# A change to a kernel

A Trainium2 kernel in raw Bass. Each change is traced through the code before it is run; then its result is given, and at the end why.

## The inputs

From the reference program:

~~~python
kernel_name = 'mk_flamingo_gated_d1_seqx_r4_0a0707'
~~~

The reference program's inputs, by name, type and shape:

~~~text
x: float32 [4, 1024, 256]
ctx_768: float32 [4, 154, 192]
mask_BxS2_bk0: bool [4, 154]
g_xattn: float32 [1]
g_ffn: float32 [1]
L0_xattn_W_q: float32 [256, 512]
L0_xattn_W_k: float32 [192, 512]
L0_xattn_W_v: float32 [192, 512]
L0_xattn_W_o: float32 [512, 256]
L0_xattn_b_o: float32 [256]
L0_ffn_gate_w: float32 [32, 256]
L0_ffn_e_bias: float32 [32]
L0_ffn_up_w: float32 [32, 128, 256]
L0_ffn_down_w: float32 [32, 256, 128]
L0_ffn_shared_up_w: float32 [512, 256]
L0_ffn_shared_down_w: float32 [256, 512]
~~~

## The kernel

This version passes the check below. Parts that the changes do not touch are left out, as marked.

~~~python
from contextlib import ExitStack
import concourse.bass as bass
from concourse import mybir
F32 = mybir.dt.float32
BF16 = mybir.dt.bfloat16
I32 = mybir.dt.int32
U32 = mybir.dt.uint32
U8 = mybir.dt.uint8
ALU = mybir.AluOpType
ACT = mybir.ActivationFunctionType
AX_X = mybir.AxisListType.X
P = 128
EPS = 1e-5
BIG = 3.0e38
RSQRT_MAGIC = 1597463007.0
ROUTED_SCALE = 2.5
N_TOK, D = 4096, 256
NB, J = 4, 154
NH, DH, INNER = 8, 64, 512
KC, MC = D // P, INNER // P
NE, NG, GE, TOPG, TOPK = 32, 8, 4, 4, 6
NT = N_TOK // P
TB = 4
NBLK = NT // TB
HJ = NH * J
NCH = -(-HJ // P)
BANK_H = (3, 3, 2)
BANK_0 = (0, 3, 6)
REGION = N_TOK + P
N_TILES = 224
N_PAIRS = N_TILES // 2
DUMMY = NE * REGION
WIN = P + 2 * J + P
MAP_A, MAP_U = KC * HJ, NCH * D
MAP = MAP_A + MAP_U
EARLY_1 = 19
AV = [(m, c) for m in range(MC) for c in range(NCH) if c * P < (2 * m + 2) * J and (c + 1) * P > 2 * m * J]
C_EYE, C_IOTA, C_BASE, C_TRI, C_CUM, C_TILE, C_EXP, C_SEG, C_PAD, C_DST = 0, 128, 160, 192, 320, 448, 672, 673, 674, 675
C_ALL = C_DST + TB * TOPK
R_ID, R_W, R_TO, R_BASE, ROW = D, D + TOPK, D + 2 * TOPK, D + 3 * TOPK, D + 3 * TOPK + 2
EARLY_2 = 29
GAP = 6
NSEG = 4
ROW_0 = DUMMY - TOPK * N_TOK
SEG_END = (12, 20, 28, NT)
DONE = [-(-((TOPK * P * t + NE * (P - 1)) // P) // 2) for t in SEG_END[:-1]]
PART_LOAD = {56: 0, 58: 1, 60: 2, 62: 3, 64: 4, 66: 5, 68: 6, 70: 7, 72: 8, 74: 9, 76: 10, 78: 11,
             81: 12, 84: 13, 87: 14, 90: 15, 93: 16, 96: 17, 98: 18, 100: 19, 104: 20, 106: 21, 108: 22, 110: 23}
N_EARLY, N_LAST = len(PART_LOAD), NT - SEG_END[2]
SHARED_STEP = {2 + 6 * i: i for i in range(8 * (NBLK - GAP))}
def flamingo_block(nc, x, ctx_t, mask, g_xattn, g_ffn, w_q, w_k, w_v, w_o, b_o, gate_t, e_bias,
                   w_sh, w_moe, consts, out):
    x_tiles = x.rearrange("(t p) d -> p t d", p=P)
    out_tiles = out.rearrange("(t p) d -> t p d", p=P)
    rows = nc.dram_tensor("routed_rows", [DUMMY + NE * P + P, ROW], F32, kind="Internal").ap()
    parts = nc.dram_tensor("token_parts", [TOPK * N_TOK + N_TILES * P, D], F32, kind="Internal").ap()
    part_tiles = parts[0:TOPK * N_TOK, :].rearrange("(t p k) d -> t p (k d)", p=P, k=TOPK)
    with ExitStack() as ctx:
        def sb(name, shape, dt):
            return ctx.enter_context(nc.sbuf_tensor(name, shape, dt))
        def sem(name):
            return ctx.enter_context(nc.semaphore(name))
        ps = ctx.enter_context(nc.psum_tensor("ps", [P, 8, 512], F32))
        x_all = sb("x_all", [P, NT, D], F32)
        big = sb("big", [P, NB * MAP], F32)
        maps_a = [big[:, b * MAP:b * MAP + MAP_A].rearrange("p (c n) -> p c n", c=KC) for b in range(NB)]
        maps_u = [big[:, b * MAP + MAP_A:(b + 1) * MAP].rearrange("p (c n) -> p c n", c=NCH) for b in range(NB)]
# ... lines 68 to 80 left out
        bias_e = sb("bias_e", [P, NE], F32)
        bias_o = sb("bias_o", [P, D], F32)
        gates = sb("gates", [P, 2], F32)
        tanh_g = sb("tanh_g", [P, 2], F32)
        tri_bf = sb("tri_bf", [P, P], BF16)
        ones_bf = sb("ones_bf", [P, P], BF16)
        pad_row = sb("pad_row", [P, ROW], F32)
        st1 = sb("st1", [P, 4, 6], F32)
        mv1 = sb("mv1", [P, NT, 2], F32)
        rstd1 = sb("rstd1", [P, NT], F32)
        nwt = sb("nwt", [P, 3, NT], F32)
        st2 = sb("st2", [P, 6], F32)
        mv2 = sb("mv2", [P, TB, 2], F32)
        rstd2 = sb("rstd2", [P, TB], F32)
        x_n1 = sb("x_n1", [P, 2, D], F32)
        x1t = sb("x1t", [P, KC, P], F32)
        x_n2 = sb("x_n2", [P, 8, ROW], F32)
        mid = sb("mid", [P, 12 * ROW + 2 * 1024], F32)
        ring = mid[:, 0:12 * ROW].rearrange("p (r j d) -> p r j d", r=6, j=2)
        hid = sb("hid", [P, 2, 4, TB * P], F32)
        h_late = hid[:, 1, :, :]
        h_odd = big[:, NE * 512:NE * 512 + 4 * TB * P].rearrange("p (s n) -> p s n", s=4)
        h_shared = [h_late, h_odd] * 3 + [h_late] * 2
        x_n2b = big[:, NE * 512 + 4 * TB * P:NE * 512 + 4 * TB * P + TB * ROW].rearrange("p (t d) -> p t d", t=TB)
        hid_0 = hid[:, 0, :, :].rearrange("p s n -> p (s n)")
        att = sb("att", [P, 3 * NCH * P], F32)
        prob = att[:, 0:2 * NCH * P].rearrange("p (r n) -> p r n", r=2)
        prob_t = att[:, 2 * NCH * P:3 * NCH * P]
        xt = att[:, 0:1024].rearrange("p (r n) -> p r n", r=2)
        h_tok = att[:, 1024:1536].rearrange("p (r n) -> p r n", r=2)
# ... lines 111 to 114 left out
        y_sb = hid[:, 0, :, :]
        sums = big[:, 0:N_LAST * TOPK * D].rearrange("p (r k d) -> p r k d", r=N_LAST, k=TOPK)
        parts_sb = [a.rearrange("p (k d) -> p k d", k=TOPK) for a in (
            big[:, NE * 512:NE * 512 + TOPK * D], big[:, NE * 512 + TOPK * D:NE * 512 + 2 * TOPK * D],
# ... lines 119 to 166 left out
        wk, wv, wq, wo = [flat[:, i * 1024:(i + 1) * 1024].rearrange("p (c n) -> p c n", c=n)
                          for i, n in enumerate((2, 2, MC, MC))]
        ctx_s = prob_t[:, 0:2 * NB * J].rearrange("p (c n) -> p c n", c=2)
        k_pad = prob[:, :, 0:HJ].rearrange("p b (h j) -> p b h j", h=NH)
# ... lines 171 to 184 left out
        s_mp = sem("map_psum")
        s_ma = sem("map_saved_by_act")
        s_mv = sem("map_saved_by_dve")
# ... lines 188 to 196 left out
        s_pt = sem("prob_t")
        s_av = sem("attn_out_psum")
        s_x1 = sem("residual_ready")
# ... lines 200 to 238 left out
        s_pp = sem("parts_psum")
        s_fin = sem("tile_finished")
        s_st = sem("output_stored")
        def normed(t):
            return x_n2[:, t % 8, :] if t < NT - TB else x_n2b[:, t % TB, :]
        def normed_blk(b):
            return x_n2[:, TB * (b % 2):TB * (b % 2) + TB, :] if b < NBLK - 1 else x_n2b
        block = ctx.enter_context(nc.Block())
        def map_groups():
            for b in range(NB):
                if b == 0:
                    for m in range(MC):
                        yield "k", 0, m
                    for m in range(MC):
                        yield "v", 0, m
                for n in range(6):
                    yield "a", b, n
                if b == 1:
                    for m in range(MC):
                        yield "k", 1, m
                for n in range(5):
                    yield "u", b, n
                if b == 1:
                    for m in range(MC):
                        yield "v", 1, m
        groups = list(map_groups())
        first_of = {}
        last_of = {}
        for g, (kind, b, n) in enumerate(groups):
            first_of.setdefault((kind, b), g)
            last_of[kind, b] = g
        def saved(eng, g):
            return (g + 2) // 2 if eng == 0 else (g + 1) // 2
        @block.sync
        def _(sp):
            for dst, src in ((wk, w_k), (ctx_s, ctx_t), (wv, w_v)):
                sp.dma_start(dst, src).then_inc(s_wk, 16)
            for dst, src in ((wq, w_q), (wo, w_o)):
                sp.dma_start(dst, src).then_inc(s_wq, 16)
            for i in range(4):
                sp.dma_start(x_all[:, 8 * i:8 * i + 8, :], x_tiles[:, 8 * i:8 * i + 8, :]).then_inc(s_x[i], 16)
            sp.dma_start(w_shared[:], w_sh).then_inc(s_sh, 16)
            sp.wait_ge(s_ready, 1)
            sp.dma_start(rows[DUMMY:DUMMY + NE * P, :].rearrange("(t p) d -> p t d", p=P),
                         pad_row[:].unsqueeze(1).broadcast_to([P, NE, ROW])).then_inc(s_zf, 16)
            for i, (a, b, tiles) in enumerate(((0, EARLY_1, 16), (EARLY_1, EARLY_2, 24), (EARLY_2, NE, 32))):
                sp.wait_ge(s_av, tiles)
                sp.dma_start(w_exp[:, a:b, :], w_moe[:, a:b, :]).then_inc(s_we[i], 16)
            sp.wait_ge(s_end, 1)
            regs = [[sp.alloc_register(f"sp_row_{i}_{j}") for j in range(4)] for i in range(4)]
            for q in range(NE // 4):
                sp.load(regs[q % 4], end_i[0:1, 4 * q:4 * q + 4])
                for j in range(4):
                    at = sp.snap(regs[q % 4][j], min_val=0, max_val=DUMMY)
                    sp.dma_start(rows[bass.ds(at, P), :], pad_row[:]).then_inc(s_zf, 16)
            for i in range(2):
                sp.wait_ge(s_sca[i], 16 * 24 * 4)
            sp.wait_ge(s_zf, 16 * (NE + 1))
            sp.wait_ge(s_row, 1)
            sp.wait_ge(s_up, 4 * 5)
            def load_rows(p):
                if p % 2 == 0:
                    sp.load(regs[p // 2 % 4], row_i[0:1, 2 * p:2 * p + 4])
                if p >= 6:
                    sp.wait_ge(s_xtp, p - 5)
                    sp.wait_ge(s_pick, (p - 6) // 2 + 1)
                for j in range(2):
                    at = sp.snap(regs[p // 2 % 4][p % 2 * 2 + j], min_val=0, max_val=DUMMY + NE * P)
                    sp.dma_start(ring[:, p % 6, j, :], rows[bass.ds(at, P), :]).then_inc(s_ld[p % 6], 16)
            for p in range(N_PAIRS):
                load_rows(p)
            sp.wait_ge(s_edn, N_PAIRS)
            for i in range(4):
                sp.wait_ge(s_ys[i], 32 * (N_PAIRS // 4))
            for i in range(N_LAST):
                sp.dma_start(sums[:, i, :, :].rearrange("p k d -> p (k d)"), part_tiles[NT - N_LAST + i]).then_inc(s_pl2[i], 16)
            sp.wait_ge(s_st, 16 * NT)
        @block.gpsimd
        def _(pool):
            nc.gpsimd.memset(v_pad[:, :, :, :], 0.0)
            nc.gpsimd.memset(prob[:, :, :], 0.0)
            nc.gpsimd.memset(pad_row[:], 0.0)
            nc.gpsimd.memset(x_n2[:, :, R_BASE:ROW], 0.0)
            nc.gpsimd.memset(skip_m[:], 0.0)
            nc.gpsimd.memset(run[:], 0.0)
            nc.gpsimd.memset(x_n1[:, :, 0:1], 1.0)
            nc.gpsimd.memset(ones_bf[:], 1.0).then_inc(s_clr, 1)
            pool.wait_ge(s_mask, 1)
            pool.wait_ge(s_ready, 1)
            for b in range(NB):
                pool.wait_ge(s_ma, saved(0, last_of["a", b]))
                pool.wait_ge(s_mv, saved(1, last_of["a", b]))
                nc.gpsimd.tensor_copy(maps_a[b][0:1, 0, :].rearrange("p (h j) -> p h j", h=NH),
                                      mask_f[:, b:b + 1, :].broadcast_to([1, NH, J]))
                pool.wait_ge((s_ma, s_mv)[first_of["u", b] % 2], saved(first_of["u", b] % 2, first_of["u", b]))
                nc.gpsimd.tensor_tensor(maps_u[b][:, 0, :], maps_u[b][:, 0, :], bias_o[:], ALU.add)
                nc.gpsimd.tensor_tensor(maps_u[b][0:J - P, 1, :], maps_u[b][0:J - P, 1, :], bias_o[0:J - P, :],
                                        ALU.add).then_inc(s_mfix, 1)
            def normalise(T):
                pool.wait_ge(s_rs, T + 1)
                p3 = prob[:, T % 2, 0:HJ].rearrange("p (h j) -> p h j", h=NH)
                nc.gpsimd.tensor_tensor(p3, p3, rsum[:, T % 2, :].unsqueeze(2).broadcast_to([P, NH, J]),
                                        ALU.mult).then_inc(s_pn, 1)
            def scatter(t):
                b = t // TB
                pool.wait_ge(s_slot, b + 1)
                for k in range(TOPK):
                    nc.gpsimd.indirect_dma_start(
                        rows, bass.IndirectOffsetOnAxis(ap=slots[:, t, k:k + 1], axis=0), normed(t), None
                    ).then_inc(s_sca[b % 2], 16)
            for T in range(NT + 10):
                if T >= 10:
                    scatter(T - 10)
                if T < NT:
                    normalise(T)
            for p in range(N_PAIRS):
                pool.wait_ge(s_ey[p % 2], p // 2 + 1)
                for j in range(2):
                    nc.gpsimd.indirect_dma_start(
                        parts, bass.IndirectOffsetOnAxis(ap=place[:, p // 2 % 4, p % 2 * 2 + j:p % 2 * 2 + j + 1], axis=0),
                        y_sb[:, p % 4, j * D:(j + 1) * D], None).then_inc(s_ys[p % 4], 16)
        @block.scalar
        def _(act):
            A = nc.scalar
# ... lines 363 to 366 left out
            act.dma_start(bias_e[:], e_bias.partition_broadcast(P)).then_inc(s_const, 16)
            act.dma_start(gate_w[:], gate_t).then_inc(s_const, 16)
            act.dma_start(mask_u8, mask.rearrange("(a b) j -> a b j", a=1)).then_inc(s_mrow, 16)
            act.wait_ge(s_const, 16 * 6)
            A.activation(tanh_g[:], gates[:], ACT.Tanh).then_inc(s_tanh, 1)
            act.drain()
            for g, (kind, b, n) in enumerate(groups):
                if g % 2:
                    continue
                bank = g % 8
                act.wait_ge(s_mp, g + 1)
                if kind == "a":
                    c, q = n // 3, n % 3
                    size = BANK_H[q] * J
                    at = BANK_0[q] * J
                    A.activation(maps_a[b][:, c, at:at + size], ps[:, bank, 0:size], ACT.Copy, scale=DH ** -0.5).then_inc(s_ma, 1)
                elif kind == "u":
                    A.activation(maps_u[b][:, 2 * n:2 * n + 2, :].rearrange("p c n -> p (c n)"), ps[:, bank, :],
                                 ACT.Copy, scale=tanh_g[:, 0:1]).then_inc(s_ma, 1)
                else:
                    if b == 1:
                        act.wait_ge(s_mp, last_of["a" if kind == "k" else "u", 1] + 1)
                    for i in range(2):
                        r = slice(i * DH, (i + 1) * DH)
                        src = ps[r, bank, 0:2 * J].rearrange("p (b j) -> p b j", b=2)
                        dst = k_pad[r, :, 2 * n + i, :] if kind == "k" else v_pad[r, :, n, P + i * J:P + (i + 1) * J]
                        ins = A.activation(dst, src, ACT.Copy)
                    ins.then_inc(s_ma, 1)
            def exps(T, q):
                act.wait_ge(s_max, 3 * T + q + 1)
                if q == 0 and T >= 2:
                    act.wait_ge(s_ptp, 3 * T - 3)
                for i in range(BANK_H[q]):
                    h = BANK_0[q] + i
                    ins = A.activation(prob[:, T % 2, h * J:(h + 1) * J], ps[:, q, i * J:(i + 1) * J], ACT.Exp,
                                       bias=nmax[:, T % 2, h:h + 1], accum_out=esum[:, T % 2, h:h + 1])
                ins.then_inc(s_exp, 1)
            def save_x1t(T):
                act.wait_ge(s_x1p, T + 1)
                A.activation(x1t[:, :, :].rearrange("p c n -> p (c n)"), ps[:, 6, 0:256], ACT.Copy).then_inc(s_x1t, 1)
            def save_prob_t(T, g):
                act.wait_ge(s_ptp, 3 * T + g + 1)
                if g == 0 and T >= 1:
                    act.wait_ge(s_av, T)
                n = 256 if g == 2 else 512
                A.activation(prob_t[:, 512 * g:512 * g + n], ps[:, 3 + g % 2, 0:n], ACT.Copy).then_inc(s_pt, 1)
            def hidden(i, s):
                act.wait_ge(s_up, 4 * i + s + 1)
                if s == 0 and i >= 2:
                    act.wait_ge(s_dn, 2 * (i if i == GAP else i - 1))
                h = h_shared[i][:, s, :]
                A.activation(h, ps[:, s, :], ACT.Relu).then_inc(s_relu, 1)
                act.drain()
                A.activation(h, h, ACT.Square).then_inc(s_h, 1)
            def hidden_late(i, s):
                act.wait_ge(s_up, 4 * i + s + 1)
                if s == 0 and i == GAP:
                    act.wait_ge(s_dn, 2 * GAP)
                if s == 0 and i > GAP:
                    act.wait_ge(s_dn2, 4 * (i - GAP))
                h = h_late[:, s, :]
                A.activation(h, ps[:, 4, :], ACT.Relu).then_inc(s_relu, 1)
                act.drain()
                A.activation(h, h, ACT.Square).then_inc(s_h, 1)
            def save_x2t(b, j):
                act.wait_ge(s_x2p, 2 * b + j + 1)
                if b == NBLK - 1:
                    act.wait_ge(s_av, NT)
                A.activation(x2t[b][:, :, 256 * j:256 * j + 256].rearrange("p c (t n) -> p c t n", t=2),
                             ps[:, 5 - j, :].rearrange("p (t c n) -> p c t n", t=2, c=KC), ACT.Copy).then_inc(s_x2t, 1)
            def logits_exp(b):
                act.wait_ge(s_lg, b + 1)
                if b >= 1:
                    act.wait_ge(s_sel, b)
                A.activation(exp_l[:, :, :].rearrange("p t e -> p (t e)"), ps[:, 5, 0:P], ACT.Exp, scale=-1.0).then_inc(s_le, 1)
            save_x1t(0)
            for T in range(NT + 1):
# ... lines 444 to 469 left out
            def save_rows_t(p):
                act.wait_ge(s_xtp, p + 1)
                if p >= 2:
                    act.wait_ge(s_eup, p - 1)
                A.activation(xt[:, p % 2, :], ps[:, p % 2, :], ACT.Copy).then_inc(s_xts, 1)
            def square(p):
                act.wait_ge(s_ehp, p + 1)
                if p >= 2:
                    act.wait_ge(s_edn, p - 1)
                A.activation(h_t[:, p % 2, :], ps[:, 2 + p % 2, 256:512], ACT.Square).then_inc(s_eht, 1)
            def save_out(p):
                act.wait_ge(s_edn, p + 1)
                act.wait_ge(s_pick, p // 2 + 1)
                if p >= 4:
                    act.wait_ge(s_ys[p % 4], 32 * (p // 4))
                for j in range(2):
                    ins = A.activation(y_sb[:, p % 4, j * D:(j + 1) * D], ps[:, 6, j * D:(j + 1) * D], ACT.Copy,
                                       scale=pair_w[:, p // 2 % 4, j, 0:1])
                ins.then_inc(s_ey[0], 1)
            def load_parts(t):
                if t in (0, *SEG_END):
                    done = DONE[(0, *SEG_END).index(t)]
                    for i in range(4):
                        act.wait_ge(s_ys[i], 32 * -(-(done - i) // 4))
                if t == 0:
                    act.wait_ge(s_dn, 2 * GAP)
                if t >= 3:
                    act.wait_ge(s_fin, t - 2)
                act.dma_start(parts_sb[t % 3].rearrange("p k d -> p (k d)"), part_tiles[t]).then_inc(s_pl[t % 3], 16)
            def store(t):
                act.wait_ge(s_fin, t + 1)
                act.dma_start(out_tiles[t], x_all[:, t, :]).then_inc(s_st, 16)
            save_rows_t(0)
            for p in range(N_PAIRS + 1):
                if p + 1 < N_PAIRS:
                    save_rows_t(p + 1)
                if p < N_PAIRS:
                    square(p)
                if p % 2:
                    save_out(p - 1)
                if p in SHARED_STEP and SHARED_STEP[p] % 8 < 4:
                    hidden_late(GAP + SHARED_STEP[p] // 8, SHARED_STEP[p] % 8)
                if p in PART_LOAD:
                    load_parts(PART_LOAD[p])
                if p - 6 in PART_LOAD:
                    store(PART_LOAD[p - 6])
            for t in range(PART_LOAD[N_PAIRS - 4], NT):
                if N_EARLY <= t + 2 < NT - N_LAST:
                    load_parts(t + 2)
                store(t)
        @block.vector
        def _(dve):
            V = nc.vector
            dve.wait_ge(s_wq, 32)
            V.tensor_tensor(wq[:, :, 1:D], wq[:, :, 1:D], wq[:, :, 0:1].broadcast_to([P, MC, D - 1]), ALU.subtract)
            dve.drain()
            V.memset(wq[:, :, 0:1], 0.0).then_inc(s_wqc, 1)
            def newton(var, y, a, half, tmp):
                V.tensor_scalar(a, var, EPS, None, ALU.add)
                V.tensor_scalar(half, var, EPS, -0.5, ALU.add, ALU.mult)
                dve.drain()
                V.tensor_scalar(tmp.bitcast(I32), a.bitcast(I32), 1, None, ALU.logical_shift_right)
                dve.drain()
                V.tensor_scalar(y.bitcast(I32), tmp.bitcast(I32), -1.0, RSQRT_MAGIC, ALU.mult, ALU.add)
                dve.drain()
                for _ in range(3):
                    V.tensor_tensor(a, y, y, ALU.mult)
                    dve.drain()
                    V.tensor_tensor(a, a, half, ALU.mult)
                    dve.drain()
                    V.scalar_tensor_tensor(y, a, 1.5, y, ALU.add, ALU.mult)
                    dve.drain()
            dve.wait_ge(s_const, 16 * 6)
            dve.wait_ge(s_tanh, 1)
            dve.wait_ge(s_mrow, 16)
            V.tensor_scalar(mask_f, mask_u8, -1.0, BIG, ALU.add, ALU.mult).then_inc(s_mask, 1)
            V.tensor_copy(tri_bf[:], cst[:, C_TRI:C_TRI + P])
            V.tensor_scalar(bias_o[:], bias_o[:], tanh_g[:, 0:1], None, ALU.mult)
            dve.wait_ge(s_clr, 1)
            V.memset(pad_row[:, R_BASE:R_BASE + 1], 1.0)
            V.tensor_copy(exp_m[:], exp_p.broadcast_to([P, P])).then_inc(s_ready, 1)
            done = 0
            for g, (kind, b, n) in enumerate(groups):
                if g % 2 == 0:
                    continue
                bank = g % 8
                dve.wait_ge(s_mp, g + 1)
                if kind == "a":
                    c, q = n // 3, n % 3
                    size = BANK_H[q] * J
                    at = BANK_0[q] * J
                    V.tensor_scalar(maps_a[b][:, c, at:at + size], ps[:, bank, 0:size], DH ** -0.5, None, ALU.mult).then_inc(s_mv, 1)
                elif kind == "u":
                    V.tensor_scalar(maps_u[b][:, 2 * n:2 * n + 2, :].rearrange("p c n -> p (c n)"), ps[:, bank, :],
                                    tanh_g[:, 0:1], None, ALU.mult).then_inc(s_mv, 1)
                else:
                    if b == 1:
                        dve.wait_ge(s_mp, last_of["a" if kind == "k" else "u", 1] + 1)
                    for i in range(2):
                        r = slice(i * DH, (i + 1) * DH)
                        src = ps[r, bank, 0:2 * J].rearrange("p (b j) -> p b j", b=2)
                        dst = k_pad[r, :, 2 * n + i, :] if kind == "k" else v_pad[r, :, n, P + i * J:P + (i + 1) * J]
                        ins = V.tensor_copy(dst, src)
                    ins.then_inc(s_mv, 1)
                if g >= 17 and done < NT:
                    dve.wait_ge(s_x[done // 8], 16)
                    for i in range(2):
                        V.bn_stats(st1[:, done % 4 + i, :], x_all[:, done + i, :])
                    dve.drain()
                    for i in range(2):
                        V.bn_aggr(mv1[:, done + i, :], st1[:, done % 4 + i, :])
                    done += 2
            dve.drain()
            newton(mv1[:, :, 1], rstd1[:], nwt[:, 0, :], nwt[:, 1, :], nwt[:, 2, :])
            def norm_in(T):
                if T >= 2:
                    dve.wait_ge(s_x1p, T - 1)
                V.tensor_scalar(x_n1[:, T % 2, 1:D], x_all[:, T, 1:D], mv1[:, T, 0:1], rstd1[:, T:T + 1],
                                ALU.subtract, ALU.mult).then_inc(s_xn1, 1)
            def maxima(T, q):
                dve.wait_ge(s_sc, 3 * T + q + 1)
                h, n = BANK_0[q], BANK_H[q]
                V.tensor_reduce(nmax[:, T % 2, h:h + n], ps[:, q, 0:n * J].rearrange("p (a j) -> p a j", a=n),
                                op=ALU.max, axis=AX_X, negate=True).then_inc(s_max, 1)
            def invert(T):
                dve.wait_ge(s_exp, 3 * T + 3)
                V.reciprocal(rsum[:, T % 2, :], esum[:, T % 2, :]).then_inc(s_rs, 1)
            def residual(T):
                dve.wait_ge(s_av, T + 1)
                V.tensor_tensor(x_all[:, T, :], ps[:, 7, 0:D], x_all[:, T, :], ALU.add).then_inc(s_x1, 1)
                dve.drain()
                V.bn_stats(st2[:], x_all[:, T, :])
                dve.drain()
                V.bn_aggr(mv2[:, T % TB, :], st2[:])
            def norm_out(b):
                dve.drain()
                newton(mv2[:, :, 1], rstd2[:], nwt[:, 0, 0:TB], nwt[:, 1, 0:TB], nwt[:, 2, 0:TB])
                if 2 <= b < NBLK - 1:
                    dve.wait_ge(s_x2p, 2 * (b - 1))
                    dve.wait_ge(s_sca[b % 2], 16 * 24 * (b // 2))
                for i in range(TB):
                    T = TB * b + i
                    V.tensor_scalar(normed(T)[:, 0:D], x_all[:, T, :], mv2[:, i, 0:1], rstd2[:, i:i + 1],
                                    ALU.subtract, ALU.mult).then_inc(s_xn2, 1)
            def add_shared(i, h):
                dve.wait_ge(s_dn, 2 * i + h + 1)
                x2 = x_all[:, TB * i + 2 * h:TB * i + 2 * h + 2, :].rearrange("p t d -> p (t d)")
                V.scalar_tensor_tensor(x2, ps[:, 6 + h, :], tanh_g[:, 1:2], x2, ALU.mult, ALU.add).then_inc(s_acc, 1)
            def add_late(t):
                dve.wait_ge(s_dn2, t - TB * GAP + 1)
                V.scalar_tensor_tensor(x_all[:, t, :], ps[:, 5, t % 2 * D:(t % 2 + 1) * D], tanh_g[:, 1:2], x_all[:, t, :],
                                       ALU.mult, ALU.add).then_inc(s_acc2, 1)
            first, other, low, chosen = [grp[:, i, :, :] for i in range(4)]
            def router_groups(b):
                dve.wait_ge(s_le, b + 1)
                V.tensor_scalar(score[:], exp_l[:], 1.0, None, ALU.add)
                dve.drain()
                V.reciprocal(score[:], score[:])
                dve.drain()
                V.tensor_tensor(biased[:], score[:], bias_e[:].unsqueeze(1).broadcast_to([P, TB, NE]), ALU.add)
                dve.drain()
                V.tensor_tensor(mx[:], biased[:, :, 0:NE:2], biased[:, :, 1:NE:2], ALU.max)
                V.tensor_tensor(mn[:], biased[:, :, 0:NE:2], biased[:, :, 1:NE:2], ALU.min)
                dve.drain()
                V.tensor_tensor(first, mx[:, :, 0:16:2], mx[:, :, 1:16:2], ALU.max)
                V.tensor_tensor(other, mx[:, :, 0:16:2], mx[:, :, 1:16:2], ALU.min)
                V.tensor_tensor(low, mn[:, :, 0:16:2], mn[:, :, 1:16:2], ALU.max)
                dve.drain()
                V.tensor_tensor(other, other, low, ALU.max)
                dve.drain()
                V.tensor_tensor(first, first, other, ALU.add)
                dve.drain()
                for i in range(TB):
                    V.max(best[:, i, :], first[:, i, :])
                dve.drain()
                for i in range(TB):
                    V.max_index(best_i[:, i, :], best[:, i, :], first[:, i, :])
                dve.drain()
                V.tensor_copy(best_f[:], best_i[:])
                dve.drain()
                V.tensor_tensor(hot_g[:], iota_e[:, 0:NG].unsqueeze(1).unsqueeze(1).broadcast_to([P, TB, TOPG, NG]),
                                best_f[:, :, 0:TOPG].unsqueeze(3).broadcast_to([P, TB, TOPG, NG]), ALU.is_equal)
                dve.drain()
                V.tensor_reduce(chosen, hot_g[:].rearrange("p t k g -> p t g k"), op=ALU.max, axis=AX_X)
                dve.drain()
                V.tensor_tensor(masked[:].rearrange("p t (g e) -> p t g e", g=NG),
                                biased[:].rearrange("p t (g e) -> p t g e", g=NG),
                                chosen.unsqueeze(3).broadcast_to([P, TB, NG, GE]), ALU.mult)
                dve.drain()
                V.tensor_scalar(masked[:], masked[:], 0.0, None, ALU.add)
                dve.drain()
            def router_select(b):
                for i in range(TB):
                    V.max(best[:, i, :], masked[:, i, :])
                dve.drain()
                for i in range(TB):
                    V.max_index(best_i[:, i, :], best[:, i, :], masked[:, i, :])
                dve.drain()
                V.tensor_copy(best_f[:], best_i[:])
                dve.drain()
                V.tensor_tensor(hot[:], iota_e.unsqueeze(1).unsqueeze(1).broadcast_to([P, TB, TOPK, NE]),
                                best_f[:, :, 0:TOPK].unsqueeze(3).broadcast_to([P, TB, TOPK, NE]), ALU.is_equal)
                dve.drain()
                V.tensor_copy(normed_blk(b)[:, :, R_ID:R_ID + TOPK], best_f[:, :, 0:TOPK])
                V.tensor_reduce(sel[:], hot[:].rearrange("p t k e -> p t e k"), op=ALU.max, axis=AX_X).then_inc(s_sel, 1)
            def router_weights(b):
                r = normed_blk(b)
                w = weight[:]
                V.tensor_scalar(r[:, :, R_TO:R_TO + TOPK], cst[:, C_DST:C_DST + TB * TOPK].rearrange("p (t k) -> p t k", t=TB),
                                float(TB * b * P * TOPK), None, ALU.add)
                V.tensor_tensor(picked[:], hot[:], score[:].unsqueeze(2).broadcast_to([P, TB, TOPK, NE]), ALU.mult)
                dve.drain()
                V.tensor_reduce(w, picked[:], op=ALU.add, axis=AX_X)
                dve.drain()
                V.tensor_reduce(total[:], w, op=ALU.add, axis=AX_X)
                dve.drain()
                V.tensor_scalar(total[:], total[:], 1e-20, None, ALU.add)
                dve.drain()
                V.reciprocal(total[:], total[:])
                dve.drain()
                V.tensor_scalar(total[:], total[:], tanh_g[:, 1:2], ROUTED_SCALE, ALU.mult, ALU.mult)
                dve.drain()
                V.tensor_tensor(r[:, :, R_W:R_W + TOPK], w, total[:].unsqueeze(2).broadcast_to([P, TB, TOPK]), ALU.mult)
                dve.drain()
            def rank_taken(b):
                dve.wait_ge(s_rk, b + 1)
                V.tensor_tensor(slot_e[:], ps[:, 5, 0:P].rearrange("p (t e) -> p t e", t=TB),
                                base_e.unsqueeze(1).broadcast_to([P, TB, NE]), ALU.add).then_inc(s_rkr, 1)
            def router_slots(b):
                V.tensor_reduce(run_d[:], sel[:].rearrange("p t e -> p e t"), op=ALU.add, axis=AX_X)
                dve.drain()
                V.tensor_tensor(live, live, run_d[:], ALU.add)
                V.tensor_tensor(picked[:], hot[:], slot_e[:].unsqueeze(2).broadcast_to([P, TB, TOPK, NE]), ALU.mult)
                dve.drain()
                if TB * (b + 1) in SEG_END[:-1]:
                    seg = SEG_END.index(TB * (b + 1)) + 1
                    V.tensor_copy(run[:, seg * NE:(seg + 1) * NE], live)
                V.tensor_reduce(slot_f[:], picked[:], op=ALU.add, axis=AX_X)
                dve.drain()
                V.tensor_copy(slots[:, TB * b:TB * b + TB, :], slot_f[:]).then_inc(s_slot, 1)
            norm_in(0)
            norm_in(1)
            for T in range(NT + 1):
                if T >= 2:
                    residual(T - 2)
                if T % 4 == 1 and T >= 9:
                    rank_taken((T - 9) // 4)
                if T < NT:
                    maxima(T, 0)
                if T + 2 < NT:
                    norm_in(T + 2)
                if T < NT:
                    maxima(T, 1)
                    maxima(T, 2)
                if T % 4 == 1 and T >= 9:
                    router_slots((T - 9) // 4)
                if T % 4 == 3 and T >= 7:
                    router_groups((T - 7) // 4)
                if T % 4 == 0 and T >= 8:
                    router_select((T - 8) // 4)
                if T < NT:
                    invert(T)
                if T % 4 == 1 and T >= 5:
                    norm_out((T - 5) // 4)
                if T % 4 == 0 and 8 <= T < NT:
                    router_weights((T - 8) // 4)
            residual(NT - 1)
            V.memset(x_n2b[:, :, R_BASE:ROW], 0.0).then_inc(s_spare, 1)
            rank_taken(6)
            norm_out(7)
            router_weights(6)
            router_slots(6)
            router_groups(7)
            router_select(7)
            add_shared(0, 0)
            add_shared(0, 1)
            router_weights(7)
            rank_taken(7)
            router_slots(7)
            dve.wait_ge(s_cnt, 1)
            V.tensor_tensor(end_i[:], ps[0:1, 4, 256:256 + NE], base_e[0:1, :], ALU.add).then_inc(s_end, 1)
            V.tensor_scalar(tiles_i, ps[:, 4, 0:256], float(P - 1), None, ALU.add)
            dve.drain()
            V.tensor_scalar(tiles_i, tiles_i, 7, None, ALU.logical_shift_right)
            dve.drain()
            V.tensor_copy(tiles_c, tiles_i)
            dve.drain()
            V.tensor_tensor(tiles_f, tiles_c[:, 0:P], tiles_c[:, P:2 * P], ALU.subtract).then_inc(s_til, 1)
            V.tensor_scalar(spill, iota_t, float(P), cst[:, C_PAD:C_PAD + 1], ALU.mult, ALU.add)
            add_shared(1, 0)
            add_shared(1, 1)
# ... lines 761 to 768 left out
            dve.drain()
            V.scalar_tensor_tensor(inside, iota_t, cum[:], inside, ALU.is_lt, ALU.mult).then_inc(s_pst, 1)
            V.tensor_scalar(row_0, iota_t[0:1, :], float(P), float(ROW_0), ALU.mult, ALU.add)
            dve.drain()
# ... lines 773 to 796 left out
            def relu(p):
                dve.wait_ge(s_eup, p + 1)
                if p >= 2:
                    dve.wait_ge(s_ehp, p - 1)
                V.tensor_scalar(h_tok[:, p % 2, :], ps[:, 2 + p % 2, 0:256], 0.0, None, ALU.max).then_inc(s_ere, 1)
            def save_out(p):
                dve.wait_ge(s_edn, p + 1)
                if p >= 4:
                    dve.wait_ge(s_ys[p % 4], 32 * (p // 4))
                w = pair_w[:, p // 2 % 4, 2:4, 0]
                V.tensor_tensor(y_sb[:, p % 4, :].rearrange("p (j d) -> p j d", j=2),
                                ps[:, 7, :].rearrange("p (j d) -> p j d", j=2),
                                w.unsqueeze(2).broadcast_to([P, 2, D]), ALU.mult).then_inc(s_ey[1], 1)
            def add_parts(t, step):
                g = parts_sb[t % 3]
                if step == 0:
                    dve.wait_ge(s_pl[t % 3], 16 * (t // 3 + 1))
                    V.tensor_tensor(g[:, 0:3, :], g[:, 0:3, :], g[:, 3:6, :], ALU.add)
                elif step == 1:
                    V.tensor_tensor(g[:, 0, :], g[:, 0, :], g[:, 1, :], ALU.add)
                    V.tensor_tensor(x_all[:, t, :], x_all[:, t, :], g[:, 2, :], ALU.add)
                else:
                    V.tensor_tensor(x_all[:, t, :], x_all[:, t, :], g[:, 0, :], ALU.add).then_inc(s_fin, 1)
            pick_rows(0)
            for p in range(N_PAIRS + 1):
# ... lines 822 to 838 left out
            for t in range(NT - N_LAST, NT):
                g = sums[:, t - NT + N_LAST, :, :]
                dve.wait_ge(s_pl2[t - NT + N_LAST], 16)
                V.tensor_tensor(g[:, 0, :], g[:, 0, :], g[:, 1, :], ALU.add)
                dve.drain()
                V.tensor_tensor(x_all[:, t, :], x_all[:, t, :], g[:, 0, :], ALU.add)
                dve.drain()
                dve.wait_ge(s_pp, t - NT + N_LAST + 1)
                V.tensor_tensor(x_all[:, t, :], ps[:, t % 4, 0:D], x_all[:, t, :], ALU.add).then_inc(s_fin, 1)
        @block.tensor
        def _(pe):
            M = nc.tensor.matmul
            pe.wait_ge(s_clr, 1)
            pe.wait_ge(s_wk, 16 * 3)
            for g, (kind, b, n) in enumerate(groups):
                bank = g % 8
                if g >= 8:
                    pe.wait_ge((s_ma, s_mv)[g % 2], saved(g % 2, g - 8))
                if kind in "kv":
                    w = wk if kind == "k" else wv
                    for c in range(2):
                        ins = M(ps[:, bank, 0:2 * J], w[:, c, n * P:(n + 1) * P], ctx_s[:, c, 2 * b * J:2 * (b + 1) * J],
                                start=c == 0, stop=c == 1)
                elif kind == "a":
                    if n == 0:
                        pe.wait_ge(s_wqc, 1)
                        pe.wait_ge(s_ma, saved(0, last_of["k", b // 2]))
                        pe.wait_ge(s_mv, saved(1, last_of["k", b // 2]))
                    c, q = n // 3, n % 3
                    for i in range(BANK_H[q]):
                        h = BANK_0[q] + i
                        ins = M(ps[:, bank, i * J:(i + 1) * J], wq[:, h // 2, c * P:(c + 1) * P], k_pad[:, b % 2, h, :],
                                start=True, stop=True, skip_group_check=True)
                else:
                    if n == 0:
                        pe.wait_ge(s_ma, saved(0, last_of["v", b // 2]))
                        pe.wait_ge(s_mv, saved(1, last_of["v", b // 2]))
                    for c in (2 * n, 2 * n + 1):
                        pairs = [m for m, ch in AV if ch == c]
                        for m in pairs:
                            at = P + c * P - 2 * m * J
                            ins = M(ps[:, bank, c % 2 * D:(c % 2 + 1) * D], v_pad[:, b % 2, m, at:at + P], wo[:, m, :],
                                    start=m == pairs[0], stop=m == pairs[-1], skip_group_check=True)
                ins.then_inc(s_mp, 1)
            pe.wait_ge(s_ma, saved(0, len(groups) - 1))
            pe.wait_ge(s_mv, saved(1, len(groups) - 1))
            pe.wait_ge(s_ready, 1)
            def normed_1_t(T):
                pe.wait_ge(s_xn1, T + 1)
                if T >= 1:
                    pe.wait_ge(s_x1t, T)
                for c in range(KC):
                    ins = nc.tensor.transpose(ps[:, 6, c * P:(c + 1) * P], x_n1[:, T % 2, c * P:(c + 1) * P], ident)
                ins.then_inc(s_x1p, 1)
            def scores(T):
                b = T // (NT // NB)
                pe.wait_ge(s_x1t, T + 1)
                if T % (NT // NB) == 0:
                    pe.wait_ge(s_mfix, b + 1)
                for q, nh in enumerate(BANK_H):
                    if T >= 1:
                        pe.wait_ge(s_exp, 3 * T - 2 + q)
                    n = slice(BANK_0[q] * J, (BANK_0[q] + nh) * J)
                    for c in range(KC):
                        ins = M(ps[:, q, 0:nh * J], x1t[:, c, :], maps_a[b][:, c, n], start=c == 0, stop=c == KC - 1,
                                skip_group_check=True)
                    ins.then_inc(s_sc, 1)
                    if q == 1 and T % 4 == 3 and T >= 7:
                        logits((T - 7) // 4)
            def probs_t(T, g):
                if g == 0:
                    pe.wait_ge(s_pn, T + 1)
                    if T >= 1:
                        pe.wait_ge(s_pt, 3 * T)
                elif g == 2:
                    pe.wait_ge(s_pt, 3 * T + 1)
                for c in range(4 * g, min(4 * g + 4, NCH)):
                    ins = nc.tensor.transpose(ps[:, (3, 4, 3)[g], c % 4 * P:(c % 4 + 1) * P],
                                              prob[:, T % 2, c * P:(c + 1) * P], ident)
                ins.then_inc(s_ptp, 1)
            def attn_out(T):
                b = T // (NT // NB)
                if T >= 1:
                    pe.wait_ge(s_x1, T)
                for c in range(NCH):
                    if c % 4 == 0:
                        pe.wait_ge(s_pt, 3 * T + c // 4 + 1)
                    ins = M(ps[:, 7, 0:D], prob_t[:, c * P:(c + 1) * P], maps_u[b][:, c, :], start=c == 0, stop=c == NCH - 1)
                ins.then_inc(s_av, 1)
            def normed_2_t(b, j):
                pe.wait_ge(s_xn2, TB * b + 2 * j + 2)
                if j == 1:
                    pe.wait_ge(s_pt, 3 * min(TB * b + 6, NT))
                elif b >= 1:
                    pe.wait_ge(s_rkr, b)
                for i in range(2):
                    T = TB * b + 2 * j + i
                    for c in range(KC):
                        ins = nc.tensor.transpose(ps[:, 5 - j, i * 256 + c * P:i * 256 + (c + 1) * P],
                                                  normed(T)[:, c * P:(c + 1) * P], ident)
                ins.then_inc(s_x2p, 1)
            def logits(b):
                pe.wait_ge(s_x2t, 2 * b + 2)
                for i in range(TB):
                    for c in range(KC):
                        ins = M(ps[:, 5, i * NE:(i + 1) * NE], x2t[b][:, c, i * P:(i + 1) * P], gate_w[:, c, :],
                                start=c == 0, stop=c == KC - 1, skip_group_check=True)
                ins.then_inc(s_lg, 1)
            def ranks(b):
                pe.wait_ge(s_sel, b + 1)
                if b >= 1:
                    pe.wait_ge(s_slot, b)
                o = ps[:, 5, 0:P].rearrange("p (t e) -> p t e", t=TB)
                M(o, tri_bf[:], sel[:], start=True, stop=False, skip_group_check=True)
                M(o, ones_bf[:], live.unsqueeze(1).broadcast_to([P, TB, NE]), start=False, stop=False, skip_group_check=True)
                for i in range(TB - 1):
                    ins = M(o[:, i + 1:TB, :], ones_bf[:], sel[:, i:i + 1, :].broadcast_to([P, TB - 1 - i, NE]),
                            start=False, stop=i == TB - 2, skip_group_check=True)
                ins.then_inc(s_rk, 1)
# ... lines 958 to 969 left out
            def down(i):
                pe.wait_ge(s_h, 4 * i + 4)
                for h in range(2):
                    if i == 0:
                        pe.wait_ge((s_x1t, s_x1)[h], NT)
                    else:
                        pe.wait_ge(s_acc, 2 * i - 1 + h)
# ... lines 977 to 981 left out
            def up_late(i, s):
                if s == 0:
                    pe.wait_ge(s_x2t, 2 * i + 2)
                pe.wait_ge(s_relu, 4 * i + s)
                for c in range(KC):
                    ins = M(ps[:, 4, :], up_sh[:, c, s, :], x2t[i][:, c, :], start=c == 0, stop=c == KC - 1)
                ins.then_inc(s_up, 1)
            def down_late(t):
                if t % TB == 0:
                    pe.wait_ge(s_h, t + TB)
                if t > TB * GAP:
                    pe.wait_ge(s_acc2, t - TB * GAP)
                for s in range(4):
                    ins = M(ps[:, 5, t % 2 * D:(t % 2 + 1) * D], h_late[:, s, t % TB * P:(t % TB + 1) * P], down_sh[:, s, :],
                            start=s == 0, stop=s == 3, skip_group_check=True)
                ins.then_inc(s_dn2, 1)
# ... lines 998 to 1031 left out
            M(ps[:, 4, P:2 * P], run[:, 0:P], ones_bf[:], start=True, stop=True, skip_group_check=True)
            M(ps[:, 4, 2 * P:2 * P + NE], ones_bf[:], live, start=True, stop=True, skip_group_check=True).then_inc(s_cnt, 1)
            for s in range(4):
                up(3, s)
            pe.wait_ge(s_til, 1)
            M(ps[:, 4, 384:512], cum_tri, tiles_f, start=True, stop=True, skip_group_check=True).then_inc(s_cum, 1)
            down(2)
            pe.wait_ge(s_pst, 1)
            M(ps[:, 5, 0:N_TILES], skip_m[:], inside, start=True, stop=True, skip_group_check=True)
            M(ps[:, 5, 256:256 + N_TILES], exp_m[:], inside, start=True, stop=True, skip_group_check=True).then_inc(s_tab, 1)
            for s in range(4):
                up(4, s)
# ... lines 1044 to 1063 left out
            def expert(p, j):
                return pe.snap(regs[p // 2 % 2][p % 2 * 2 + j], min_val=0, max_val=NE - 1)
# ... lines 1066 to 1078 left out
            def hidden_t(p):
                pe.wait_ge(s_ere, p + 1)
                if p >= 2:
                    pe.wait_ge(s_eht, p - 1)
                for j in range(2):
                    ins = nc.tensor.transpose(ps[:, 2 + p % 2, 256 + j * P:256 + (j + 1) * P], h_tok[:, p % 2, j * P:(j + 1) * P], ident)
                ins.then_inc(s_ehp, 1)
# ... lines 1086 to 1118 left out
_INS = ["x", "ctx_t", "mask", "g_xattn", "g_ffn", "w_q", "w_k", "w_v", "w_o", "b_o", "gate_t", "e_bias",
        "w_sh", "w_moe", "consts"]
def kernel(x, ctx_768, mask_BxS2_bk0, g_xattn, g_ffn, L0_xattn_W_q, L0_xattn_W_k, L0_xattn_W_v, L0_xattn_W_o,
# ... lines 1122 to 1129 left out
    def by_rows(a, chunks):
        a = np.asarray(a, f32)
        full = np.zeros((chunks * P, a.shape[1]), f32)
        full[:a.shape[0]] = a
        return full.reshape(chunks, P, -1).transpose(1, 0, 2)
# ... lines 1135 to 1165 left out
    for name in _INS:
        a = np.ascontiguousarray(arrays[name])
        feeds[f"in_{name}"] = a
        args.append(nc.dram_tensor(f"in_{name}", a.shape, mybir.dt.from_np(a.dtype), kind="ExternalInput").ap())
    out = nc.dram_tensor("out", arrays["x"].shape, F32, kind="ExternalOutput").ap()
# ... lines 1171 to 1174 left out
~~~

## The check

Each version is built for the chip and then run in the instruction-level simulator with its race detector on. The run must end, and the outputs must be finite and agree with the reference within bounds. A version can fail by a data race, a semaphore race, a deadlock, NaN or inf, wrong values, a read of memory that it has not written, or a refusal by the build. The simulator fills memory that was never written with NaN and refuses most reads of bytes that still belong to an earlier tile. The race detector takes semaphore waits and drains, with what follows from them, as order. Queue order serves between TensorE's matmuls and transposes, except in the row-tile case below; on another engine it does not order a compute instruction's write after an earlier compute instruction's read, whatever the distance. It also counts as data races, when nothing orders them, two engines on one PSUM bank and 32-partition quadrant, reads included; two matmuls from different row tiles of one tiling mode into one bank and quadrant; and two Pool instructions in which different Q7 cores both read or both write the same 16 partitions, the cores being counted from each operand's start partition. A wait on an engine's compute instruction covers its earlier compute instructions. Most reads of SBUF or PSUM bytes last written under another tensor's name are refused, padding included.

## Change 1, to the kernel above

~~~diff
--- before.py
+++ after.py
@@ -26,6 +26,8 @@
 NCH = -(-HJ // P)
 BANK_H = (3, 3, 2)
 BANK_0 = (0, 3, 6)
+MAP_HEADS = ([(0, 0), (2, 0), (4, 0)], [(1, 0), (3, 0), (5, 0)], [(6, 0), (6, 1)], [(7, 0), (7, 1)],
+             [(0, 1), (2, 1), (4, 1)], [(1, 1), (3, 1), (5, 1)])
 REGION = N_TOK + P
 N_TILES = 224
 N_PAIRS = N_TILES // 2
@@ -261,6 +263,11 @@
                 if b == 1:
                     for m in range(MC):
                         yield "v", 1, m
+        def map_dst(b, n):
+            maps = maps_a[b].rearrange("p c (h j) -> p c h j", h=NH)
+            if n in (2, 3):
+                return maps[:, :, 6 + n % 2, :]
+            return maps[:, n // 4, n % 2:6:2, :]
         groups = list(map_groups())
         first_of = {}
         last_of = {}
@@ -305,13 +312,20 @@
                 for j in range(2):
                     at = sp.snap(regs[p // 2 % 4][p % 2 * 2 + j], min_val=0, max_val=DUMMY + NE * P)
                     sp.dma_start(ring[:, p % 6, j, :], rows[bass.ds(at, P), :]).then_inc(s_ld[p % 6], 16)
+            def store(t):
+                sp.wait_ge(s_fin, t + 1)
+                sp.dma_start(out_tiles[t], x_all[:, t, :]).then_inc(s_st, 16)
             for p in range(N_PAIRS):
                 load_rows(p)
+                if p - 13 in PART_LOAD:
+                    store(PART_LOAD[p - 13])
             sp.wait_ge(s_edn, N_PAIRS)
             for i in range(4):
                 sp.wait_ge(s_ys[i], 32 * (N_PAIRS // 4))
             for i in range(N_LAST):
                 sp.dma_start(sums[:, i, :, :].rearrange("p k d -> p (k d)"), part_tiles[NT - N_LAST + i]).then_inc(s_pl2[i], 16)
+            for t in range(PART_LOAD[100], NT - N_LAST):
+                store(t)
             sp.wait_ge(s_st, 16 * NT)
         @block.gpsimd
         def _(pool):
@@ -376,10 +390,8 @@
                 bank = g % 8
                 act.wait_ge(s_mp, g + 1)
                 if kind == "a":
-                    c, q = n // 3, n % 3
-                    size = BANK_H[q] * J
-                    at = BANK_0[q] * J
-                    A.activation(maps_a[b][:, c, at:at + size], ps[:, bank, 0:size], ACT.Copy, scale=DH ** -0.5).then_inc(s_ma, 1)
+                    src = ps[:, bank, 0:len(MAP_HEADS[n]) * J].rearrange("p (h j) -> p h j", j=J)
+                    A.activation(map_dst(b, n), src, ACT.Copy, scale=DH ** -0.5).then_inc(s_ma, 1)
                 elif kind == "u":
                     A.activation(maps_u[b][:, 2 * n:2 * n + 2, :].rearrange("p c n -> p (c n)"), ps[:, bank, :],
                                  ACT.Copy, scale=tanh_g[:, 0:1]).then_inc(s_ma, 1)
@@ -496,9 +508,6 @@
                 if t >= 3:
                     act.wait_ge(s_fin, t - 2)
                 act.dma_start(parts_sb[t % 3].rearrange("p k d -> p (k d)"), part_tiles[t]).then_inc(s_pl[t % 3], 16)
-            def store(t):
-                act.wait_ge(s_fin, t + 1)
-                act.dma_start(out_tiles[t], x_all[:, t, :]).then_inc(s_st, 16)
             save_rows_t(0)
             for p in range(N_PAIRS + 1):
                 if p + 1 < N_PAIRS:
@@ -511,12 +520,11 @@
                     hidden_late(GAP + SHARED_STEP[p] // 8, SHARED_STEP[p] % 8)
                 if p in PART_LOAD:
                     load_parts(PART_LOAD[p])
-                if p - 6 in PART_LOAD:
-                    store(PART_LOAD[p - 6])
-            for t in range(PART_LOAD[N_PAIRS - 4], NT):
-                if N_EARLY <= t + 2 < NT - N_LAST:
-                    load_parts(t + 2)
-                store(t)
+            for t in range(N_EARLY, NT - N_LAST):
+                load_parts(t)
+            for t in range(NT - N_LAST, NT):
+                act.wait_ge(s_fin, t + 1)
+                act.dma_start(out_tiles[t], x_all[:, t, :]).then_inc(s_st, 16)
         @block.vector
         def _(dve):
             V = nc.vector
@@ -555,10 +563,8 @@
                 bank = g % 8
                 dve.wait_ge(s_mp, g + 1)
                 if kind == "a":
-                    c, q = n // 3, n % 3
-                    size = BANK_H[q] * J
-                    at = BANK_0[q] * J
-                    V.tensor_scalar(maps_a[b][:, c, at:at + size], ps[:, bank, 0:size], DH ** -0.5, None, ALU.mult).then_inc(s_mv, 1)
+                    src = ps[:, bank, 0:len(MAP_HEADS[n]) * J].rearrange("p (h j) -> p h j", j=J)
+                    V.tensor_scalar(map_dst(b, n), src, DH ** -0.5, None, ALU.mult).then_inc(s_mv, 1)
                 elif kind == "u":
                     V.tensor_scalar(maps_u[b][:, 2 * n:2 * n + 2, :].rearrange("p c n -> p (c n)"), ps[:, bank, :],
                                     tanh_g[:, 0:1], None, ALU.mult).then_inc(s_mv, 1)
@@ -596,7 +602,7 @@
                 V.reciprocal(rsum[:, T % 2, :], esum[:, T % 2, :]).then_inc(s_rs, 1)
             def residual(T):
                 dve.wait_ge(s_av, T + 1)
-                V.tensor_tensor(x_all[:, T, :], ps[:, 7, 0:D], x_all[:, T, :], ALU.add).then_inc(s_x1, 1)
+                V.tensor_tensor(x_all[:, T, :], ps[:, 7, T % 2 * D:T % 2 * D + D], x_all[:, T, :], ALU.add).then_inc(s_x1, 1)
                 dve.drain()
                 V.bn_stats(st2[:], x_all[:, T, :])
                 dve.drain()
@@ -864,11 +870,18 @@
                         pe.wait_ge(s_wqc, 1)
                         pe.wait_ge(s_ma, saved(0, last_of["k", b // 2]))
                         pe.wait_ge(s_mv, saved(1, last_of["k", b // 2]))
-                    c, q = n // 3, n % 3
-                    for i in range(BANK_H[q]):
-                        h = BANK_0[q] + i
-                        ins = M(ps[:, bank, i * J:(i + 1) * J], wq[:, h // 2, c * P:(c + 1) * P], k_pad[:, b % 2, h, :],
-                                start=True, stop=True, skip_group_check=True)
+                    if n % 2:
+                        continue
+                    if g >= 7:
+                        pe.wait_ge((s_ma, s_mv)[(g + 1) % 2], saved((g + 1) % 2, g - 7))
+                    for i in range(len(MAP_HEADS[n])):
+                        for half in range(2):
+                            h, c = MAP_HEADS[n + half][i]
+                            r = slice(half * DH, (half + 1) * DH)
+                            ins = M(ps[:, (bank + half) % 8, i * J:(i + 1) * J], wq[r, h // 2, c * P:(c + 1) * P],
+                                    k_pad[r, b % 2, h, :], start=True, stop=True, skip_group_check=True)
+                            if half == 0 and i == len(MAP_HEADS[n]) - 1:
+                                ins.then_inc(s_mp, 1)
                 else:
                     if n == 0:
                         pe.wait_ge(s_ma, saved(0, last_of["v", b // 2]))
@@ -918,12 +931,13 @@
                 ins.then_inc(s_ptp, 1)
             def attn_out(T):
                 b = T // (NT // NB)
-                if T >= 1:
-                    pe.wait_ge(s_x1, T)
+                if T >= 2:
+                    pe.wait_ge(s_x1, T - 1)
+                av = T % 2 * D
                 for c in range(NCH):
                     if c % 4 == 0:
                         pe.wait_ge(s_pt, 3 * T + c // 4 + 1)
-                    ins = M(ps[:, 7, 0:D], prob_t[:, c * P:(c + 1) * P], maps_u[b][:, c, :], start=c == 0, stop=c == NCH - 1)
+                    ins = M(ps[:, 7, av:av + D], prob_t[:, c * P:(c + 1) * P], maps_u[b][:, c, :], start=c == 0, stop=c == NCH - 1)
                 ins.then_inc(s_av, 1)
             def normed_2_t(b, j):
                 pe.wait_ge(s_xn2, TB * b + 2 * j + 2)
~~~

### Trace

**1. Hunks, in order.**
- `MAP_HEADS` is a new table giving a (head, chunk) list for each "a" group n = 0..5.
- `map_dst(b, n)` is the destination view in `maps_a[b]`, replacing the contiguous slice.
- SP gains `store(t)` at p−13, and stores 19..27 in the tail. It touches `s_fin`, `s_st` and `x_all`.
- ACT evacuates "a" groups through `map_dst`.
- ACT loses its stores at p−6. Its tail becomes loads 24..27 and stores 28..31.
- DVE evacuates "a" groups through `map_dst`.
- `residual` reads bank 7 at column half T % 2.
- PE computes two "a" groups per trip with 64-row matmuls in two banks.
- `attn_out` writes the half `av` of bank 7, and its wait falls from `s_x1 >= T` to `s_x1 >= T-1`.

**2. Do MAP_HEADS and map_dst name the same places?** n=0 gives heads 0,2,4 of chunk 0; `maps[:, 0, 0:6:2, :]` matches. n=1 gives 1,3,5, matched by `1:6:2`. n=2 gives (6,0),(6,1), matched by `maps[:, :, 6, :]`, shape [P,2,154]. n=3 is the same for head 7. n=4 and n=5 give `n // 4` = 1 with even and odd heads. The source is 3·154 = 462 or 2·154 = 308 fp32 columns, within 512. All 16 (head, chunk) pairs appear once.

**3. Is a 64-row contraction enough?** `k_pad[r, :, 2 * n + i, :]` is filled only on rows i·64 to i·64+63, where i is the head's parity. The other half is zero from Pool's memset of `prob`. Even n holds even heads and uses half 0; odd n uses half 1. The dropped products were zero. Both operands start at partition 0 or 64, which suits a row tile.

**4. Group numbering and semaphores.** The sequence is k0 0–3, v0 4–7, a0 8–13, u0 14–18, a1 19–24, k1 25–28, u1 29–33, v1 34–37, a2 38–43, u2 44–48, a3 49–54, u3 55–59.
- At g=8, PE waits for group 0 (ACT) and `saved(1, 1)` = 1 (DVE), then fills banks 0 and 1. The last half-0 matmul increments `s_mp` to 9 and the final `ins` increments it to 10.
- Trip g=9 waits and continues without an increment. Its own wait is for group 1, already met.
- At g=19 (odd), the waits are `saved(1, 11)` = 6 and `saved(0, 12)` = 7. At g=23 the banks are 7 and 0, and the wait for group 16 covers bank 0.
- At g=53 the banks are 5 and 6, with waits for groups 45 and 46. The total reaches 60.

The consumer of group g waits for g+1, after every matmul into its bank.

**5. Do two row tiles meet in one bank?** Half 0 always writes `bank` and half 1 writes `(bank + 1) % 8`. A bank's previous user was evacuated before the new matmul, through the two waits of step 4. That supplies a semaphore path, so PE queue order across row tiles is not needed. A reader of bank g can overlap the last half-1 matmul only in a different bank.

**6. Are k_pad and the mask row safe?** Rewriting `k_pad` for k1 waits for `s_mp >= 25`, after a1's last matmul. Pool's mask write into `maps_a[b][0:1, 0, ...]` waits for both engines' counts at `last_of["a", b]`, n=5, so all six destinations are complete.

**7. Are all stores made, and can SP block its own feed?** In the loop p−13 runs to 98, and `PART_LOAD[98]` is 18, giving 0..18. `PART_LOAD[100]` is 19 and `NT - N_LAST` is 28, giving 19..27. ACT stores 28..31. That makes 32 increments of 16, as `s_st >= 512` asks. SP's store of the tile loaded at step q comes after the rows of q+13 are loaded, while the previous ACT order needed that tile finished by q+6. The needed rows are already ahead of the block. The sums loads are issued before stores 19..27, so ACT's and DVE's tails do not wait on those stores.

**8. ACT tail.** `load_parts(24)` waits for `s_fin >= 22`, and `load_parts(27)` for 25; buffer t % 3 was released by tile t−3. None of 24..27 is in `SEG_END`. The exact DVE placement of `add_parts` is left out, but the waits on finished tiles remain those used before. `s_st` is waited on only at its full total, so two issuing engines do no harm.

**9. Bank 7: do the values survive?** Tile T writes columns 0–255 or 256–511, and `residual(T)` reads the same half. Reuse by T+2 waits for `s_x1 >= T+1`, the residual of T. A `start=True` at T clears bits over the whole bank, but tile T−1's group has ended and data is not cleared. Values hold.

**10. Bank 7: may PE write one half while DVE reads the other?** The Trainium skill's PSUM page states that accesses from two engines collide by bank and 32-partition quadrant, disjoint columns included. So `attn_out(T)` must be ordered against `residual(T-1)`. The removed wait `s_x1 >= T` gave exactly that. The new wait reaches only `residual(T-2)`.

**11. Is there another path?** `attn_out(T)` waits for `s_pt`, from `save_prob_t(T, g)`, from `probs_t(T)`, from `normalise(T)`, from `invert(T)`. DVE runs `invert(T)` in trip T, where the latest residual is T−2; `residual(T-1)` opens trip T+1. That chain falls one short. In a middle trip such as T=10, ACT might run `exps(11, 0)` before `save_prob_t(10, 0)`; it waits for `maxima(11, 0)`, which follows `residual(9)`. ACT's loop body is left out, so this path can neither be claimed nor excluded.

**12. The last tile.** For T=31, `exps` has no tile 32 and `maxima(32, ...)` is guarded by `T < NT`, so step 11's escape is gone. `attn_out(31)` waits for `s_x1 >= 30`, residuals 0..29. `residual(30)` is released by `s_av >= 31`, the end of `attn_out(30)`, and reads bank 7 columns 0–255 over all partitions. Meanwhile `attn_out(31)` writes columns 256–511 of the same bank. `invert(31)` precedes `residual(30)` on DVE. Among printed PE waits, only `ranks(6)` on `s_sel >= 7`, in DVE trip 32, could cover it, and only if placed before `attn_out(31)`. The PE loop is left out. `logits(6)` sits in `scores(31)` and needs nothing from trip 32.

**13. Other users of bank 7.** `down(0)` at h=1 waits for `s_x1 >= NT`, so the shared expert stays clear of both halves.

**14. Weighing.** The map rewrite, views, counts and moved stores trace clean. The relaxed bank-7 wait leaves a TensorE write beside a VectorE read in one bank and quadrants, with no printed order at least for tiles 30 and 31. The forecast is a race report on that bank; the remaining doubt is the hidden loop order.

Verdict before the run: it fails with a data race (chance of passing: 27 in 100).

### Result

The version failed with a data race.

~~~text
PsumBankConflict: PSUM bank conflict (core 0): PE WRITE(ps) and the earlier DVE READ(ps) both use PSUM bank 7, partitions 0-31, and nothing orders them: the earlier instruction is DVE instruction #135 and engine PE is only synchronized with DVE instructions through #134.
Prior Instruction I-5898 : DVE TensorTensor wait:S[attn_out_psum]>=1 out=[dt.float32@x_all_set:[[8192, 128], [1, 256]]] in=[dt.float32@ps_set+3584:[[4096, 128], [1, 256]], dt.float32@x_all_set:[[8192, 128], [1, 256]]] op=AluOpType.add  update:S[residual_ready]++1
Current Instruction I-9075 :  PE Matmult wait:S[prob_t]>=4 out=[dt.float32@ps_set+3840:[[4096, 128], [1, 256]]] in=[dt.float32@big_set+2464:[[20096, 128], [1, 256]], dt.float32@att_set+2560:[[3840, 128], [1, 128]]] start_tensor_calc=True stop_tensor_calc=False tile_size=(128, 128) tile_position=(0, 0) 
~~~

## Trying a fix

Step 10 found this: DVE's `wait:S[attn_out_psum]>=1` read at `ps_set+3584` is `residual(0)`; PE's `wait:S[prob_t]>=4` write at `+3840` is `attn_out(1)`, same bank 7. The repair must order each tile after its predecessor's residual; the shown bank assignments offer no spare bank.

~~~diff
--- before.py
+++ after.py
@@ -932,6 +932,6 @@
             def attn_out(T):
                 b = T // (NT // NB)
-                if T >= 2:
-                    pe.wait_ge(s_x1, T - 1)
+                if T >= 1:
+                    pe.wait_ge(s_x1, T)
                 av = T % 2 * D
                 for c in range(NCH):
~~~

With `s_x1 >= T`, `attn_out(T)` starts only after `residual(T-1)` has finished reading bank 7. The alternating halves, head-pair maps and moved stores stay. The wait is the one that the passing kernel had, so it should bring no new deadlock. Some risk remains: the run stopped at tile 1, so the stores on SP and the ACT tail may hide a fault, although their counts come to 32 stores and their needed rows are loaded first. Chance of passing: 92 in 100.

The patched version passed the check.

The run confirms that `s_x1 >= T` closes the bank 7 conflict and that the stop at tile 1 hid no further fault that the check finds, in the simulator only, since the patched version was not run on a chip. The patch gives up the overlap that the two column halves were meant to allow. The halves stay but no longer serve it, so `ps[:, 7, 0:D]` on both sides would do.

## Why change 1 failed

The deciding rule, from the PSUM page of the Trainium skill and repeated by the check, is that two engines collide by bank and 32-partition quadrant, even at disjoint columns. Before the change, `pe.wait_ge(s_x1, T)` from T=1 on kept every tile's matmuls behind the previous residual.

A chip is exposed too. By the same page, an overlap in time raises `PSUM_COLLISION`, and the colliding read mostly gets wrong data. Whether these two overlap in time on a chip was not run.

The trace in hindsight. The forecast was right. Step 10 decided it, by setting the relaxed wait against the bank and quadrant rule; step 11 found the remaining chain one residual short. Both hold.

Step 11 left open an escape through `exps(11, 0)`, because ACT's loop body is left out. Step 12 therefore rested the case on tiles 30 and 31, still subject to the unseen PE loop. The message settles this for tiles 0 and 1: the corresponding escape did not hold there. Whether the pair 30 and 31 would also be reported was not run.

The patched version passes with the new map, the views and the moved stores in place, which supports steps 2 to 8 in the simulator. It also keeps the two halves, which supports step 9 on their values.

To carry over. When a PSUM buffer is split into two halves of one bank so that one engine may write while another reads, check that a wait still orders each write after the other engine's latest read of that bank and quadrant, from the first trip on; disjoint columns do not separate two engines.
